# A change to a kernel

A Trainium2 kernel in raw Bass. Each change is traced through the code before it is run; then its result is given, and at the end why.

## The inputs

From the reference program:

~~~python
kernel_name = 'mk_seq_preln_d2_jaxref_r4_fa5cc8'
~~~

The reference program's inputs, by name, type and shape:

~~~text
L0_attn_hidden_states: float32 [16, 512, 256]
L0_attn_w_q: float32 [256, 256]
L0_attn_w_k: float32 [256, 256]
L0_attn_w_v: float32 [256, 256]
L0_attn_w_o: float32 [256, 256]
L0_ffn_fast_b: float32 [16, 16]
L0_ffn_w_fc: float32 [1024, 256]
L0_ffn_w_proj: float32 [256, 1024]
L0_ffn_u: float32 [1024, 16]
L0_ffn_v: float32 [16, 256]
L0_ffn_gate: float32 []
L1_attn_qkv_w: float32 [768, 256]
L1_attn_qkv_b: float32 [768]
L1_attn_out_w: float32 [256, 256]
L1_attn_out_b: float32 [256]
L1_ffn_W_in: float32 [2040, 256]
L1_ffn_b_in: float32 [2040]
L1_ffn_W_out: float32 [256, 2040]
~~~

## The kernel

This version passes the check below. Parts that the changes do not touch are left out, as marked.

~~~python
import concourse.bass as bass
from concourse import mybir
from contextlib import ExitStack
import numpy as np
F32 = mybir.dt.float32
F16 = mybir.dt.float16
ACT = mybir.ActivationFunctionType
ALU = mybir.AluOpType
AX = mybir.AxisListType
P = 128
B, S, D = 16, 512, 256
T = S // P
KD = D // P
H = 16
HD = D // H
HH = P // HD
G = 4
NG = H // G
QSCALE = HD ** -0.5
BLK = 256
F0 = 1024
M0 = F0 // P
PAR, DEPTH = 8, 7
NODES = 2 ** (DEPTH + 1) - 1
INNER = 2 ** DEPTH - 1
LEAVES = NODES - INNER
EPS = 1e-5
RANK = 16
HI, LO = 0, 1
QPART = [HI, HI, LO]
KPART = [HI, LO, HI]
SLOTS = len(QPART)
WS = 64.0
HALF = 64
MROW = SLOTS * HD
NMR = 3 * (S // BLK)
KROWS = MROW + NMR
PAIR = 2
PAIRS = B // PAIR
PHASES = 8
ATT = {0: 0, 1: 1, 4: 2, 5: 3}
NATT = len(ATT)
UNITS = PAIR * M0
TREES = PAIR * PAR
LEAD = 7
ROWS = G * NMR
def build(nc, t, out):
    ctx = ExitStack()
    with ctx:
        def sb(name, shape, dt=F32):
            return ctx.enter_context(nc.sbuf_tensor(name, shape, dt))
        def sem(name):
            return ctx.enter_context(nc.semaphore(name))
# ... lines 54 to 60 left out
        wfc = sb("wfc", [P, 2, KD, F0], F16)
        wpt = sb("wpt", [P, M0, D], F16)
        sclb = sb("sclb", [P, 2, D])
        win = sb("win", [P, 2, KD, PAR, NODES], F16)
# ... lines 65 to 80 left out
        probs = sb("probs", [P, 2, T, G, S])
# ... lines 82 to 95 left out
        pr = probs[:].rearrange("p a b c s -> p (a b c) s")
        rr = pr[:, 0:4, :]
        r2 = pr[:, 4:8, :]
        rhi = pr[:, 8:12, :].bitcast(F16).rearrange("p a (b s) -> p (a b) s", b=2)
        rlo = pr[:, 12:16, :].bitcast(F16).rearrange("p a (b s) -> p (a b) s", b=2)
        scaled = pr[:, 24:26, :]
# ... lines 102 to 108 left out
        def halves(q):
            return x[q][:].rearrange("p (a b) d -> p a (b d)", a=2)
        def flat(lo, hi):
            return pr[:, lo:hi, :].rearrange("p a s -> p (a s)")
# ... lines 113 to 115 left out
        raw_fc = oT[:, 0:NG, :].rearrange("p a s -> p (a s)").rearrange("p (k n) -> p k n", k=KD)
        raw_pr = vn[:].rearrange("p a t h d -> p (a t h d)")[:, 0:M0 * D].rearrange("p (k n) -> p k n", k=M0)
        raw_in = qst[:].rearrange("p q a s -> p (q a s)").bitcast(F32)[:, 0:KD * PAR * NODES].rearrange("p (k n) -> p k n", k=KD)
        raw_out = kst[:].rearrange("p q a s -> p (q a s)").bitcast(F32).rearrange("p (a l e) -> p a l e", a=PAR, l=2)
        onesf, onesp = h[:, 0, 0:P], h[:, 1, 0:P]
        ps = ctx.enter_context(nc.psum_tensor("ps", [P, 8, S], F32))
# ... lines 122 to 172 left out
        fc_ps = sem("fc_ps")
        relu_rd = sem("relu_rd")
        sq = sem("sq")
        sq_hi = sem("sq_hi")
        sq_lo = sem("sq_lo")
        lg_ps = sem("lg_ps")
        lg_act = sem("lg_act")
# ... lines 180 to 200 left out
        ALL_IN = 16 * (len(loads) - PAIR)
# ... lines 202 to 208 left out
        TERN = 18
        NORM = {0: 0, 1: 1, 2: 2, 4: 3, 3: 4, 5: 5, 6: 6, 7: 7}
        DONE = {0: 0, 2: 1, 1: 2, 3: 3, 4: 4, 5: 5, 6: 6, 7: 7}
        T_BANK = {0: (7, 6), 1: (7, 6), 2: (1, 7), 3: (6, 7), 4: (0, 1), 5: (6, 7), 6: (1, 7), 7: (7, 6)}
        Q_BANK = {0: (6, 7, 6, 7), 1: (6, 7, 7, 7), 4: (0, 1, 6, 7), 5: (7, 7, 7, 7)}
        V_BANK = {0: (6, 7), 1: (7, 7), 4: (0, 1), 5: (7, 7)}
        N_BANK = {0: (7, 7, 7, 7), 1: (7, 0, 1, 7), 4: (7, 7, 7, 7), 5: (7, 6, 7, 6)}
        A_BANK = {0: (7, 0), 1: (0, 1), 4: (7, 0), 5: (7, 6)}
        P_BANK = {0: (1, 0), 1: (7, 6), 4: (1, 0), 5: (7, 6)}
        FFN = {2: 0, 3: 1, 6: 2, 7: 3}
        NFFN = len(FFN)
        def group_at(ph, g):
            return NG if ph % 2 and g == 0 else g
        def nat_h(ph):
            return h2 if ph == 1 else h[:]
        row_bank = bank[7].bitcast(F16)[0:ROWS]
        def sel_at(a, leaf):
            return bank[leaf if a < TREES - 4 else 6 + leaf]
# ... lines 227 to 232 left out
            def load(q, wrap):
                sp.dma_start(x[q][:], t["x"][bass.ds(wrap * PAIR + q, 1)].rearrange("o (t p) d -> p (o t) d", p=P)).then_inc(x_in[q], 16)
# ... lines 235 to 240 left out
            def stack_up(n, ai, c):
                hf, (dst, slots) = c // 2, ((qst, QPART), (kst, KPART))[c % 2]
                for part in (HI, LO):
                    sp.wait_ge((qk_hi, qk_lo)[part], n * 4 + (c + 1))
                    for s in range(SLOTS):
                        if slots[s] == part:
                            for half in range(2):
                                sp.dma_start(dst[half * HALF + s * HD:half * HALF + (s + 1) * HD, ai % 2, hf * G:(hf + 1) * G, :],
                                             parts[half * HALF:(half + 1) * HALF, part, c, :]).then_inc(stack[hf], 16)
            def rows_up(n, ai, g):
                sp.wait_ge(mrow_sb, n * NG + (g + 1))
                for half in range(2):
                    sp.dma_start(qst[half * HALF + MROW:half * HALF + KROWS, ai % 2, 2 * g:2 * g + 2, :],
                                 nrow[half * (ROWS // 2):(half + 1) * (ROWS // 2), g % 2, :]).then_inc(mstack[g % 2], 16)
            def send(b, q):
                sp.wait_ge(x_upd, (b * PHASES + 6 + q) * 2 + 2)
                sp.dma_start(out[bass.ds(b * PAIR + q, 1)].rearrange("o (t p) d -> p (o t) d", p=P),
                             xs[q].rearrange("p a (b d) -> p (a b) d", b=2)).then_inc(y_out[q], 16)
            def replace(b, q):
                sp.wait_ge(ln_h, b * (PHASES * T) + (7 + q) * T)
                sp.dma_start(xs[q], halves(q)).then_inc(x_kept[q], 16)
                sp.wait_ge(x_kept[q], b * 16 + 16)
                if b + 1 < PAIRS:
                    load(q, b + 1)
            for c in range(4):
                stack_up(0, 0, c)
            rows_up(0, 0, 0)
            for b in range(PAIRS):
                more = b + 1 < PAIRS
                for ai in range(NATT):
                    n = b * NATT + ai
                    if ai % 2 == 0:
                        rows_up(n, ai, 1)
                        stack_up(n + 1, ai + 1, 0)
                        stack_up(n + 1, ai + 1, 1)
                        rows_up(n, ai, 2)
                        rows_up(n, ai, 3)
                        stack_up(n + 1, ai + 1, 2)
                        stack_up(n + 1, ai + 1, 3)
                        rows_up(n + 1, ai + 1, 0)
                    else:
                        for g in range(1, NG):
                            rows_up(n, ai, g)
                    if ai == 1:
                        for c in range(4):
                            stack_up(n + 1, ai + 1, c)
                        rows_up(n + 1, ai + 1, 0)
                sp.wait_ge(pv_step, b * (NATT * H) + NATT * H)
                replace(b, 0)
                replace(b, 1)
                n4 = (b + 1) * NATT
                if more:
                    stack_up(n4, 0, 0)
                    stack_up(n4, 0, 1)
                send(b, 0)
                if more:
                    stack_up(n4, 0, 2)
                    stack_up(n4, 0, 3)
                    rows_up(n4, 0, 0)
                send(b, 1)
            for q in range(PAIR):
                sp.wait_ge(y_out[q], 16 * PAIRS + 16)
            for q in range(PAIR):
                sp.wait_ge(x_in[q], 16 * PAIRS)
                sp.wait_ge(stack[q], (16 * 4 * SLOTS) * (PAIRS * NATT))
            sp.wait_ge(mstack[0], 64 * PAIRS * NATT)
        @block.gpsimd
        def _(pool):
            nc.gpsimd.memset(mhalf[:], -0.5).then_inc(pool_set, 1)
            nc.gpsimd.memset(zero[:], 0.0).then_inc(pool_set, 1)
            pool.wait_ge(pool_set, 2)
            pool.wait_ge(w_in, ALL_IN)
            def rstd_of(b, ph):
                pool.wait_ge(ln_mv, (b * PHASES + NORM[ph]) * 7 + 7)
                nc.gpsimd.tensor_tensor(rstd[:], vpe[:], mhalf[:], ALU.pow).then_inc(ln_rstd, 1)
            def qk_low(n, c):
                pool.wait_ge(qk_sb, n * 4 + (c + 1))
                nc.gpsimd.tensor_tensor(parts[:, LO, c, :], qk[:, c % 2, :], parts[:, HI, c, :], ALU.subtract).then_inc(qk_lo, 1)
            def split_maxima(n, l, g):
                u, k = g % 2, n * (4 * NG) + 4 * g
                pool.wait_ge(max_rd, n * (H * T) + (g + 1) * (G * T))
                a = nmax[:, u] if l == 0 else nmax[:, u, :, 0:1, :].to_broadcast([P, T * 2, 2, 2])
                nc.gpsimd.tensor_tensor(np_[:, u, :, 0], a, zero[:].to_broadcast([P, T * 2, 2, 2]), ALU.add).then_inc(msplit, 1)
                pool.wait_ge(msplit, k + 1)
                nc.gpsimd.tensor_tensor(nres[:, u], a, np_[:, u, :, 0], ALU.subtract).then_inc(msplit, 1)
                pool.wait_ge(msplit, k + 2)
                nc.gpsimd.tensor_tensor(np_[:, u, :, 1], nres[:, u], zero[:].to_broadcast([P, T * 2, 2, 2]), ALU.add).then_inc(msplit, 1)
                pool.wait_ge(msplit, k + 3)
                nc.gpsimd.tensor_tensor(np_[:, u, :, 2], nres[:, u], np_[:, u, :, 1], ALU.subtract).then_inc(msplit, 1)
            def add_bias(b, q):
                pool.wait_ge(ln_h, b * (PHASES * T) + (NORM[4 + q] + 1) * T)
                nc.gpsimd.tensor_tensor(x[q][:], x[q][:], bo[:].rearrange("p (o d) -> p o d", o=1).to_broadcast([P, T, D]),
                                        ALU.add).then_inc(xb_done, 1)
            def square(b, c):
                pool.wait_ge(relu_rd, b * UNITS + (c + 1))
                nc.gpsimd.tensor_tensor(r2[:, c % 4, :], rr[:, c % 4, :], rr[:, c % 4, :], ALU.mult).then_inc(sq, 1)
            def square_low(b, c):
                pool.wait_ge(sq_hi, b * UNITS + (c + 1))
                nc.gpsimd.tensor_tensor(rlo[:, c % M0, :], r2[:, c % 4, :], rhi[:, c % M0, :], ALU.subtract).then_inc(sq_lo, 1)
            def ffn_residual(b, q):
                for half in range(2):
                    pool.wait_ge(scl_mul, (b * PAIR + q) * 2 + (half + 1))
                    nc.gpsimd.tensor_tensor(halves(q)[:, half, :], scaled[:, half, :], halves(q)[:, half, :], ALU.add).then_inc(x_upd, 1)
            def attention_even(b, ph):
                n, l = b * NATT + ATT[ph], ph // 4
                if l:
                    rstd_of(b, 5)
                split_maxima(n, l, 1)
                qk_low(n + 1, 0)
                split_maxima(n, l, 2)
                qk_low(n + 1, 1)
                split_maxima(n, l, 3)
                if l:
                    add_bias(b, 0)
                qk_low(n + 1, 2)
                split_maxima(n + 1, l, 0)
                qk_low(n + 1, 3)
            def attention_odd(b, ph):
                n, l = b * NATT + ATT[ph], ph // 4
                split_maxima(n, l, 1)
                split_maxima(n, l, 2)
                split_maxima(n, l, 3)
                if l:
                    add_bias(b, 1)
                rstd_of(b, ph + 1)
            def leaf_low(b, a):
                for leaf, rows in ((0, INNER), (1, LEAVES)):
                    pool.wait_ge(mhi_sb, b * (2 * TREES) + (2 * a + leaf + 1))
                    nc.gpsimd.tensor_tensor(mlo[0:rows, a % 2, leaf, :], masked[0:rows, a % 2, leaf, :],
                                            mhi[0:rows, a % 2, leaf, :], ALU.subtract).then_inc(mlo_sb, 1)
            rstd_of(0, 0)
            for c in range(4):
                qk_low(0, c)
            split_maxima(0, 0, 0)
            rstd_of(0, 1)
            for b in range(PAIRS):
                more = b + 1 < PAIRS
                attention_even(b, 0)
                attention_odd(b, 1)
                for c in range(M0):
                    square(b, c)
                ffn_residual(b, 0)
                rstd_of(b, 4)
                rstd_of(b, 3)
                n2 = b * NATT + 2
                for c in range(4):
                    qk_low(n2, c)
                square(b, 8)
                square(b, 9)
                square_low(b, 8)
                for c in range(10, 15):
                    square(b, c)
                    square_low(b, c - 1)
                split_maxima(n2, 1, 0)
                square(b, 15)
                square_low(b, 14)
                square_low(b, 15)
                ffn_residual(b, 1)
                attention_even(b, 4)
                attention_odd(b, 5)
                n4 = (b + 1) * NATT
                for a in range(TREES):
                    if a == 5:
                        rstd_of(b, 7)
                    if more and a == 6:
                        rstd_of(b + 1, 0)
                    if more and a == 9:
                        qk_low(n4, 0)
                        qk_low(n4, 1)
                    if more and a == 10:
                        rstd_of(b + 1, 1)
                    if more and a == 11:
                        qk_low(n4, 2)
                        qk_low(n4, 3)
                    leaf_low(b, a)
                    if more and a == 14:
                        split_maxima(n4, 0, 0)
        @block.scalar
        def _(act):
            act.wait_ge(w_in, ALL_IN)
            nc.scalar.activation(wabs, raw_fc.rearrange("p k n -> p (k n)"), ACT.Abs).then_inc(abs_done, 1)
            act.wait_ge(mean_ps, 2)
            nc.scalar.activation(wabs, raw_pr.rearrange("p k n -> p (k n)"), ACT.Abs).then_inc(abs_done, 1)
            act.wait_ge(g1_ps, 2)
            nc.scalar.activation(g1, ps[0:RANK, 4:6, :].rearrange("p a s -> p (a s)"), ACT.Copy).then_inc(g1_sb, 1)
            for i, (raw, hi, lo) in enumerate(w_parts):
                if i == len(w_parts) - 1:
                    act.wait_ge(tern, TERN)
                nc.scalar.activation(hi, raw, ACT.Copy, scale=WS).then_inc(w_hi, 1)
            def hT_high(b, ph, k):
                act.wait_ge(hT_ps, (b * PHASES + NORM[ph]) * KD + (k + 1))
                nc.scalar.activation(hT[ph % 2][:, HI, k, :], bank[T_BANK[ph][k]], ACT.Copy).then_inc(hT_hi, 1)
            def qk_read(n, ph, c):
                l = ph // 4
                act.wait_ge(qk_ps, n * 4 + (c + 1))
                scale = (1.0 if c % 2 else QSCALE) / WS
                bias = bqk[:, c:c + 1] if l else 0.0
                src = bank[Q_BANK[ph][c]]
                nc.scalar.activation(parts[:, HI, c, :], src, ACT.Identity, scale=scale, bias=bias).then_inc(qk_hi, 1)
                if c >= 2:
                    act.wait_ge(qk_lo, n * 4 + (c - 1))
                nc.scalar.activation(qk[:, c % 2, :], src, ACT.Identity, scale=scale, bias=bias).then_inc(qk_sb, 1)
            def values(n, ph, j):
                act.wait_ge(v_ps, n * 2 + (j + 1))
                nc.scalar.activation(vn[:, ph % 2, 2 * j:2 * j + 2, :, 0:HD].rearrange("p t a d -> p (t a) d"),
                                     bank[V_BANK[ph][j]].rearrange("p (a d) -> p a d", d=HD), ACT.Copy, scale=1.0 / WS).then_inc(v_sb, 1)
            def row_read(n, g):
                act.wait_ge(mrow_ps, n * NG + (g + 1))
                if g >= 2:
                    act.wait_ge(mstack[g % 2], n * (2 * 32) + 32 * (g // 2))
                nc.scalar.activation(nrow[:, g % 2, :], row_bank[:, 0:S], ACT.Copy).then_inc(mrow_sb, 1)
            def out_read(n, ph, g):
                act.wait_ge(pv_step, n * H + (g + 1) * T)
                nc.scalar.activation(oT[:, group_at(ph, g), :], bank[6], ACT.Copy).then_inc(oT_sb, 1)
            def attn_high(n, ph, k):
                act.wait_ge(aT_ps, n * KD + (k + 1))
                nc.scalar.activation(hT[ph % 2][:, HI, k, :], bank[A_BANK[ph][k]], ACT.Copy).then_inc(aT_hi, 1)
            def exps(b, ph, s, hf):
                n, g = b * NATT + ATT[ph], s // G
                act.wait_ge(exp_ps, n * (2 * H) + (2 * s + hf + 1))
                if ph == 0 and s == 4 and hf == 1:
                    for q in range(PAIR):
                        act.wait_ge(y_out[q], b * 16 + 16)
                nc.scalar.activation(probs[:, g % 2, 2 * hf:2 * hf + 2, s % G, :],
                                     ps[:, 2 + 2 * hf:4 + 2 * hf, :], ACT.Exp).then_inc(exp_rd, 1)
            def attention_even(b, ph):
                n, nxt = b * NATT + ATT[ph], ph + 1
                for s in range(H):
                    exps(b, ph, s, 0)
                    if s % G == 3 and s > 3:
                        out_read(n, ph, s // G - 1)
                    exps(b, ph, s, 1)
                    if s % G == 1:
                        row_read(*((n, (s + 3) // G) if s < 13 else (n + 1, 0)))
                    if s == 0 and nxt == 1:
                        hT_high(b, nxt, 0)
                        hT_high(b, nxt, 1)
                    if s in (2, 3) and nxt == 1:
                        qk_read(n + 1, nxt, s - 2)
                    if s in (1, 2) and nxt == 5:
                        hT_high(b, nxt, s - 1)
                    if s in (3, 4) and nxt == 5:
                        qk_read(n + 1, nxt, s - 3)
                    if s in (7, 8) and nxt < 4:
                        values(n + 1, nxt, s - 7)
                    if s in (11, 12):
                        qk_read(n + 1, nxt, s - 9)
            def attention_odd(b, ph):
                n, nxt = b * NATT + ATT[ph], ph + 1
                for s in range(H):
                    exps(b, ph, s, 0)
                    if s == 3:
                        out_read(n - 1, ph - 1, NG - 1)
                    if s % G == 3 and s > 3:
                        out_read(n, ph, s // G - 1)
                    exps(b, ph, s, 1)
                    if s % G == 1 and s < 13:
                        row_read(n, (s + 3) // G)
                    if s in (8, 9):
                        attn_high(n - 1, ph - 1, s - 8)
                    if s == 14:
                        hT_high(b, nxt, 0)
                        hT_high(b, nxt, 1)
            def relu(b, c):
                act.wait_ge(fc_ps, b * UNITS + (c + 1))
                if c >= 4:
                    act.wait_ge(sq, b * UNITS + (c - 3))
                nc.scalar.activation(rr[:, c % 4, :], bank[2 + c % 2], ACT.Relu, scale=1.0 / WS).then_inc(relu_rd, 1)
            def square_high(b, c):
                act.wait_ge(sq, b * UNITS + (c + 1))
                nc.scalar.activation(rhi[:, c % M0, :], r2[:, c % 4, :], ACT.Copy).then_inc(sq_hi, 1)
            hT_high(0, 0, 0)
            hT_high(0, 0, 1)
            qk_read(0, 0, 0)
            qk_read(0, 0, 1)
            values(0, 0, 0)
            values(0, 0, 1)
            qk_read(0, 0, 2)
            qk_read(0, 0, 3)
            row_read(0, 0)
            for b in range(PAIRS):
                more = b + 1 < PAIRS
                attention_even(b, 0)
                attention_odd(b, 1)
                n1 = b * NATT + 1
                relu(b, 0)
                relu(b, 1)
                square_high(b, 0)
                relu(b, 2)
                square_high(b, 1)
                out_read(n1, 1, NG - 1)
                for c in range(3, M0):
                    relu(b, c)
                    square_high(b, c - 1)
                square_high(b, M0 - 1)
                attn_high(n1, 1, 0)
                attn_high(n1, 1, 1)
                n2 = b * NATT + 2
                hT_high(b, 4, 0)
                hT_high(b, 4, 1)
                qk_read(n2, 4, 0)
                qk_read(n2, 4, 1)
                hT_high(b, 3, 0)
                hT_high(b, 3, 1)
                qk_read(n2, 4, 2)
                qk_read(n2, 4, 3)
                relu(b, 8)
                relu(b, 9)
                square_high(b, 8)
                for c in range(10, UNITS):
                    relu(b, c)
                    square_high(b, c - 1)
                square_high(b, 15)
                row_read(n2, 0)
                attention_even(b, 4)
                attention_odd(b, 5)
                n3, n4 = b * NATT + 3, (b + 1) * NATT
                for a in range(TREES):
                    for leaf, rows in ((1, LEAVES), (0, INNER)):
                        if leaf:
                            act.wait_ge(lg_ps, b * (2 * TREES) + (2 * a + 2))
                            if a >= 2:
                                act.wait_ge(masked_sb, b * (2 * TREES) + 2 * (a - 1))
                        else:
                            act.wait_ge(dec_sb, b * TREES + (a + 1))
                        nc.scalar.activation(actv[0:rows, a % 2, leaf, :], bank[2 + leaf][0:rows], ACT.Silu, scale=1.0 / WS,
                                             bias=bin_[0:rows, a % PAR, leaf:leaf + 1]).then_inc(lg_act, 1)
                    if a == 1:
                        out_read(n3, 5, NG - 1)
                    if a == 3:
                        attn_high(n3, 5, 0)
                        attn_high(n3, 5, 1)
                    if a == 6:
                        hT_high(b, 7, 0)
                        hT_high(b, 7, 1)
                    if more and a == 8:
                        hT_high(b + 1, 0, 0)
                        hT_high(b + 1, 0, 1)
                    if more and a == 9:
                        qk_read(n4, 0, 0)
                        qk_read(n4, 0, 1)
                    if more and a == 10:
                        values(n4, 0, 0)
                        values(n4, 0, 1)
                    if more and a == 11:
                        qk_read(n4, 0, 2)
                        qk_read(n4, 0, 3)
                    for leaf, rows in ((0, INNER), (1, LEAVES)):
                        act.wait_ge(masked_sb, b * (2 * TREES) + (2 * a + leaf + 1))
                        nc.scalar.activation(mhi[0:rows, a % 2, leaf, :], masked[0:rows, a % 2, leaf, :], ACT.Copy).then_inc(mhi_sb, 1)
                if more:
                    row_read(n4, 0)
        @block.vector
        def _(dve):
            dve.wait_ge(w_in, ALL_IN)
            nc.vector.memset(onesf, 1.0 / D).then_inc(ones_set, 1)
            nc.vector.memset(onesp, 1.0 / F0).then_inc(ones_set, 1)
            nc.vector.tensor_scalar_mul(bqk[:, 0:4:2], bqk[:, 0:4:2], QSCALE).then_inc(ones_set, 1)
            nc.vector.tensor_scalar_mul(binw[:], bin_[:], WS).then_inc(ones_set, 1)
            v3 = lambda a, k, w: a[:, 0:k * w].rearrange("p (k n) -> p k n", k=k)
            bc = lambda a, k, w: a[:, 0:w].rearrange("p (o n) -> p o n", o=1).to_broadcast([P, k, w])
            dve.wait_ge(mean_ps, 2)
            nc.vector.tensor_scalar_max(scl, ps[:, 0:2, :].rearrange("p a s -> p (a s)"), 1e-5).then_inc(tern, 1)
            dve.wait_ge(tern, 1)
            nc.vector.tensor_scalar_mul(hlf, scl, 0.5).then_inc(tern, 1)
            nc.vector.tensor_scalar_mul(nhl, scl, -0.5).then_inc(tern, 1)
            dve.wait_ge(tern, 3)
            nc.vector.tensor_tensor(v3(tgt, KD, F0), raw_fc, bc(hlf, KD, F0), ALU.is_gt).then_inc(tern, 1)
            nc.vector.tensor_tensor(v3(tlt, KD, F0), raw_fc, bc(nhl, KD, F0), ALU.is_lt).then_inc(tern, 1)
            dve.wait_ge(tern, 5)
            nc.vector.tensor_tensor(v3(tgt, KD, F0), v3(tgt, KD, F0), v3(tlt, KD, F0), ALU.subtract).then_inc(tern, 1)
            dve.wait_ge(tern, 6)
            nc.vector.tensor_tensor(v3(tgt, KD, F0), v3(tgt, KD, F0), raw_fc, ALU.subtract).then_inc(tern, 1)
            dve.wait_ge(tern, 7)
            nc.vector.tensor_tensor(raw_fc, raw_fc, v3(tgt, KD, F0), ALU.add).then_inc(tern, 1)
            dve.wait_ge(tern, 8)
            nc.vector.tensor_tensor(raw_fc, raw_fc, bc(scl, KD, F0), ALU.mult).then_inc(tern, 1)
            dve.wait_ge(mean_ps, 3)
            for i in range(2):
                nc.vector.tensor_scalar_max(sclb[:, i, :], bank[2][:, 0:D], 1e-5).then_inc(tern, 1)
            dve.wait_ge(tern, 11)
            nc.vector.tensor_scalar_mul(hlf[:, 0:D], sclb[:, 0, :], 0.5).then_inc(tern, 1)
            nc.vector.tensor_scalar_mul(nhl[:, 0:D], sclb[:, 0, :], -0.5).then_inc(tern, 1)
            dve.wait_ge(tern, 13)
            nc.vector.tensor_tensor(v3(tgt, M0, D), raw_pr, bc(hlf, M0, D), ALU.is_gt).then_inc(tern, 1)
            nc.vector.tensor_tensor(v3(tlt, M0, D), raw_pr, bc(nhl, M0, D), ALU.is_lt).then_inc(tern, 1)
            dve.wait_ge(tern, 15)
            nc.vector.tensor_tensor(wpt[:], v3(tgt, M0, D), v3(tlt, M0, D), ALU.subtract).then_inc(tern, 1)
            dve.wait_ge(tern, 16)
            nc.vector.memset(vn[:], 1.0).then_inc(vn_set, 1)
            for k in range(KD):
                dve.wait_ge(low_ps, 2 * (k + 1))
                nc.vector.scalar_tensor_tensor(
                    raw_fc[:, k, :], ps[:, [0, 6][k]:[0, 6][k] + 2, :].rearrange("p a s -> p (a s)"), gate[:, 0:1],
                    raw_fc[:, k, :], ALU.mult, ALU.add).then_inc(tern, 1)
            dve.wait_ge(tern, TERN)
            for i, (raw, hi, lo) in enumerate(w_parts):
                dve.wait_ge(w_hi, i + 1)
                nc.vector.scalar_tensor_tensor(lo, raw, WS, hi, ALU.mult, ALU.subtract).then_inc(w_lo, 1)
            def stats_of(q, tt):
                nc.vector.bn_stats(stats[:, tt, :], x[q][:, tt, :]).then_inc(ln_stats, 1)
            def arrived(b, q):
                dve.wait_ge(x_in[q], b * 16 + 16)
                for tt in range(T):
                    stats_of(q, tt)
            def moments(b, ph):
                m = b * PHASES + NORM[ph]
                even, odd = stats[:, :, 0:3], stats[:, :, 3:6]
                dve.wait_ge(ln_stats, m * T + T)
                nc.vector.tensor_tensor(mean[:], even[:, :, 1], odd[:, :, 1], ALU.add).then_inc(ln_mv, 1)
                nc.vector.tensor_tensor(dif[:], even[:, :, 1], odd[:, :, 1], ALU.subtract).then_inc(ln_mv, 1)
                nc.vector.tensor_tensor(vpe[:], even[:, :, 2], odd[:, :, 2], ALU.add).then_inc(ln_mv, 1)
                dve.wait_ge(ln_mv, m * 7 + 3)
                nc.vector.tensor_scalar(mean[:], mean[:], 0.5, None, ALU.mult).then_inc(ln_mv, 1)
                nc.vector.tensor_tensor(dif[:], dif[:], dif[:], ALU.mult).then_inc(ln_mv, 1)
                nc.vector.tensor_scalar(vpe[:], vpe[:], 1.0 / D, EPS, ALU.mult, ALU.add).then_inc(ln_mv, 1)
                dve.wait_ge(ln_mv, m * 7 + 6)
                nc.vector.scalar_tensor_tensor(vpe[:], dif[:], 0.25, vpe[:], ALU.mult, ALU.add).then_inc(ln_mv, 1)
            def normalise(b, ph):
                dve.wait_ge(ln_rstd, b * PHASES + (NORM[ph] + 1))
                for tt in range(T):
                    nc.vector.tensor_scalar(h[:, tt, :], x[ph % 2][:, tt, :], mean[:, tt:tt + 1], rstd[:, tt:tt + 1],
                                            ALU.subtract, ALU.mult).then_inc(ln_h, 1)
            def hT_low(b, ph, k):
                dve.wait_ge(hT_hi, (b * PHASES + NORM[ph]) * KD + (k + 1))
                nc.vector.tensor_tensor(hT[ph % 2][:, LO, k, :], bank[T_BANK[ph][k]], hT[ph % 2][:, HI, k, :], ALU.subtract).then_inc(hT_lo, 1)
            def values(n, ph, j):
                dve.wait_ge(v_ps, n * 2 + (j + 1))
                nc.vector.scalar_tensor_tensor(
                    vn[:, ph % 2, 2 * j:2 * j + 2, :, 0:HD],
                    bank[V_BANK[ph][j]].rearrange("p (t a d) -> p t a d", t=2, d=HD), 1.0 / WS,
                    bv[:].rearrange("p (o a d) -> p o a d", o=1, d=HD).to_broadcast([P, 2, H, HD]), ALU.mult, ALU.add).then_inc(v_sb, 1)
            def maxima(n, l, e, tts):
                u, half, slot = e // G % 2, e % 2, e % G // 2
                for tt in tts:
                    dve.wait_ge(max_ps, n * (H * T) + (T * e + tt + 1))
                    if l == 0:
                        nc.vector.tensor_reduce(nmax[:, u, 2 * tt + half, :, slot], bank[tt % 2].rearrange("p (a s) -> p a s", s=BLK),
                                                AX.X, ALU.max, negate=True).then_inc(max_rd, 1)
                    else:
                        nc.vector.tensor_reduce(nmax[:, u, 2 * tt + half, 0, slot:slot + 1], bank[tt % 2],
                                                AX.X, ALU.max, negate=True).then_inc(max_rd, 1)
            def natural(n, ph, tt):
                nat = bank[N_BANK[ph][tt]].rearrange("p (a c) -> p a c", c=2 * HD)
                dve.wait_ge(nat_ps, n * T + (tt + 1))
                nc.vector.reciprocal(rden[:, tt, :], nat[:, :, HD]).then_inc(rden_sb, 1)
                dve.wait_ge(rden_sb, n * T + (tt + 1))
                nc.vector.tensor_tensor(nat_h(ph)[:, tt, :].rearrange("p (a d) -> p a d", d=HD), nat[:, :, 0:HD],
                                        rden[:, tt, :].rearrange("p (a o) -> p a o", o=1).to_broadcast([P, H, HD]),
                                        ALU.mult).then_inc(attn_sb, 1)
            def attn_low(n, ph, k):
                dve.wait_ge(aT_hi, n * KD + (k + 1))
                nc.vector.tensor_tensor(hT[ph % 2][:, LO, k, :], bank[A_BANK[ph][k]], hT[ph % 2][:, HI, k, :], ALU.subtract).then_inc(aT_lo, 1)
            def attn_residual(b, ph, half):
                q = ph % 2
                dve.wait_ge(proj_ps, (b * NATT + ATT[ph]) * 2 + (half + 1))
                if ph // 4 == 1:
                    dve.wait_ge(xb_done, b * PAIR + (q + 1))
                nc.vector.scalar_tensor_tensor(halves(q)[:, half, :], bank[P_BANK[ph][half]], 1.0 / WS, halves(q)[:, half, :],
                                               ALU.mult, ALU.add).then_inc(x_upd, 1)
            def stats_after(b, ph, half):
                q = ph % 2
                dve.wait_ge(x_upd, (b * PHASES + DONE[ph]) * 2 + (half + 1))
                stats_of(q, 2 * half)
                stats_of(q, 2 * half + 1)
            def ffn_scale(b, q):
                for half in range(2):
                    dve.wait_ge(acc_ps, (b * NFFN + q) * 2 + (half + 1))
                    nc.vector.tensor_tensor(scaled[:, half, :], bank[4 + half], sclb[:].rearrange("p a d -> p (a d)"), ALU.mult).then_inc(scl_mul, 1)
            def tree_residual(b, q):
                dve.wait_ge(x_kept[q], b * 16 + 16)
                for half in range(2):
                    dve.wait_ge(acc_ps, (b * NFFN + 2 + q) * 2 + (half + 1))
                    nc.vector.scalar_tensor_tensor(xs[q][:, half, :], bank[4 + half], 1.0 / WS, xs[q][:, half, :],
                                                   ALU.mult, ALU.add).then_inc(x_upd, 1)
            def square_low(b, c):
                dve.wait_ge(sq_hi, b * UNITS + (c + 1))
                nc.vector.tensor_tensor(rlo[:, c % M0, :], r2[:, c % 4, :], rhi[:, c % M0, :], ALU.subtract).then_inc(sq_lo, 1)
            def attention_even(b, ph):
                n, l, nxt = b * NATT + ATT[ph], ph // 4, ph + 1
                for s in range(H):
                    ahead = (n, l, s + LEAD) if s + LEAD < H else (n + 1, l, s + LEAD - H)
                    maxima(*ahead, (0, 1))
                    if s == 0 and l:
                        stats_after(b, 3, 0)
                        stats_after(b, 3, 1)
                    if s == 1 and l:
                        normalise(b, 5)
                    if s == 1 and not l:
                        hT_low(b, nxt, 0)
                    if s in (2, 3) and l:
                        hT_low(b, nxt, s - 2)
                    if s in (8, 9) and l:
                        values(n + 1, nxt, s - 8)
                    maxima(*ahead, (2, 3))
                    if s == 1 and not l:
                        hT_low(b, nxt, 1)
                    if s == 0 and l:
                        moments(b, 5)
            def attention_odd(b, ph):
                n, l, nxt = b * NATT + ATT[ph], ph // 4, ph + 1
                for s in range(H):
                    if s + LEAD < H:
                        maxima(n, l, s + LEAD, (0, 1))
                    if s in (4, 5):
                        natural(n - 1, ph - 1, s - 4)
                    if s in (7, 8):
                        natural(n - 1, ph - 1, s - 5)
                    if s in (9, 10):
                        attn_low(n - 1, ph - 1, s - 9)
                    if s in (11, 12):
                        attn_residual(b, ph - 1, s - 11)
                        stats_after(b, ph - 1, s - 11)
                    if s == 12:
                        moments(b, nxt)
                        normalise(b, nxt)
                    if s == 15:
                        hT_low(b, nxt, 0)
                        hT_low(b, nxt, 1)
                    if s + LEAD < H:
                        maxima(n, l, s + LEAD, (2, 3))
            arrived(0, 0)
            moments(0, 0)
            normalise(0, 0)
            hT_low(0, 0, 0)
            hT_low(0, 0, 1)
            for e in range(LEAD):
                maxima(0, 0, e, range(T))
            arrived(0, 1)
            moments(0, 1)
            normalise(0, 1)
            for b in range(PAIRS):
                more = b + 1 < PAIRS
                attention_even(b, 0)
                attention_odd(b, 1)
                n1 = b * NATT + 1
                square_low(b, 0)
                square_low(b, 1)
                for tt in range(3):
                    natural(n1, 1, tt)
                square_low(b, 2)
                natural(n1, 1, 3)
                for c in range(3, M0):
                    square_low(b, c)
                ffn_scale(b, 0)
                attn_low(n1, 1, 0)
                attn_low(n1, 1, 1)
                stats_after(b, 2, 0)
                stats_after(b, 2, 1)
                moments(b, 4)
                attn_residual(b, 1, 0)
                attn_residual(b, 1, 1)
                normalise(b, 4)
                stats_after(b, 1, 0)
                stats_after(b, 1, 1)
                hT_low(b, 4, 0)
                hT_low(b, 4, 1)
                moments(b, 3)
                normalise(b, 3)
                n2 = b * NATT + 2
                hT_low(b, 3, 0)
                hT_low(b, 3, 1)
                values(n2, 4, 0)
                values(n2, 4, 1)
                lead = [(e, tt) for e in range(LEAD) for tt in (0, 2)]
                for i, (e, tt) in enumerate(lead):
                    if i == len(lead) - 1:
# ... lines 808 to 812 left out
                def lead_tiles(i):
                    e, tt = lead[i]
                    maxima(n4, 0, e, (tt, tt + 1))
# ... lines 816 to 875 left out
        def _(pe):
# ... lines 877 to 884 left out
            pe.wait_ge(abs_done, 2)
            for k in range(M0):
                i = mm(bank[2][:, 0:D], onesp, wabs[:, k * D:(k + 1) * D], start=k == 0, stop=k == M0 - 1)
            i.then_inc(mean_ps, 1)
            for j in range(2):
# ... lines 890 to 898 left out
            PRODUCTS = ((HI, HI), (LO, HI), (HI, LO))
            def by_weight(out_ps, w, col, width, src, arrive=None):
                for k in range(KD):
                    if arrive:
                        arrive(k)
                    for i, (a, c) in enumerate(PRODUCTS):
                        ins = mm(out_ps, w[:, a, k, col:col + width], src[:, c, k, :], start=k + i == 0, stop=k == KD - 1 and i == 2)
                return ins
            def by_token(out_ps, w, tt, src):
                for k in range(KD):
                    for i, (a, c) in enumerate(PRODUCTS):
                        ins = mm(out_ps, src[:, c, k, tt * P:(tt + 1) * P], w[:, a, k, :], start=k + i == 0, stop=k == KD - 1 and i == 2)
                return ins
            def transposed(b, ph, k):
                m = b * PHASES + NORM[ph]
                pe.wait_ge(ln_h, m * T + T)
                for tt in range(T):
                    i = nc.tensor.transpose(bank[T_BANK[ph][k]][:, tt * P:(tt + 1) * P], h[:, tt, k * P:(k + 1) * P], idf[:])
                i.then_inc(hT_ps, 1)
            def hT_read(b, ph, k):
                pe.wait_ge(hT_hi, (b * PHASES + NORM[ph]) * KD + (k + 1))
                pe.wait_ge(hT_lo, (b * PHASES + NORM[ph]) * KD + (k + 1))
            def qk_unit(n, ph, c, part=None):
                l, out_ps = ph // 4, bank[Q_BANK[ph][c]]
                for k in range(KD):
                    if part in (None, k):
                        for i, (a, d) in enumerate(PRODUCTS):
                            ins = mm(out_ps, (wq, wk)[c % 2][l][:, a, k, c // 2 * P:c // 2 * P + P], hT[ph % 2][:, d, k, :],
                                     start=k + i == 0, stop=k == KD - 1 and i == 2)
                if part in (None, KD - 1):
                    ins.then_inc(qk_ps, 1)
            def v_unit(n, ph, j, part=None):
                l = ph // 4
                for i in range(2):
                    if part in (None, i):
                        ins = by_token(bank[V_BANK[ph][j]][:, i * D:(i + 1) * D], wv[l], 2 * j + i, hT[ph % 2])
                if part in (None, 1):
                    ins.then_inc(v_ps, 1)
            def maxima(n, ai, e, tt, first=True):
                v = T * e + tt
                if first and e % (2 * G) == 0 and tt == 0:
                    pe.wait_ge(stack[e // (2 * G)], n * (16 * 4 * SLOTS) + 16 * 4 * SLOTS)
                if first or v >= 2:
                    pe.wait_ge(max_rd, n * (H * T) + (v - 1))
                lo, hi = e % 2 * HALF, e % 2 * HALF + MROW
                mm(bank[tt % 2], qst[lo:hi, ai % 2, e // 2, tt * P:(tt + 1) * P], kst[lo:hi, ai % 2, e // 2, :],
                   start=True, stop=True).then_inc(max_ps, 1)
            def maxima_rows(n, g):
                pe.wait_ge(msplit, n * (4 * NG) + 4 * (g + 1))
                for tt in range(T):
                    i = nc.tensor.transpose(row_bank[:, tt * P:(tt + 1) * P], npart[:, g % 2, tt, :], idb[:])
                i.then_inc(mrow_ps, 1)
            def scores(n, ai, s, kt):
                lo, hi = s % 2 * HALF, s % 2 * HALF + KROWS
                i = mm(bank[2 + kt], kst[lo:hi, ai % 2, s // 2, kt * P:(kt + 1) * P], qst[lo:hi, ai % 2, s // 2, :], start=True, stop=True)
                if kt % 2:
                    i.then_inc(exp_ps, 1)
# ... lines 956 to 968 left out
            def natural(n, ph, tt):
                for g in range(NG):
                    i = nc.tensor.transpose(bank[N_BANK[ph][tt]][:, g * P:(g + 1) * P], oT[:, group_at(ph, g), tt * P:(tt + 1) * P], idf[:])
                i.then_inc(nat_ps, 1)
            def attn_T(n, ph, k):
                for tt in range(T):
                    i = nc.tensor.transpose(bank[A_BANK[ph][k]][:, tt * P:(tt + 1) * P], nat_h(ph)[:, tt, k * P:(k + 1) * P], idf[:])
                i.then_inc(aT_ps, 1)
            def projected(n, ph, half):
                for i in range(2):
                    ins = by_token(bank[P_BANK[ph][half]][:, i * D:(i + 1) * D], wo[ph // 4], 2 * half + i, hT[ph % 2])
                ins.then_inc(proj_ps, 1)
# ... lines 981 to 1060 left out
            def attention_odd(b, ph):
                ai, nxt = ATT[ph], ph + 1
                n = b * NATT + ai
                for s in range(H):
                    ahead = (n, ai, s + LEAD) if s + LEAD < H else None
                    if s % G == 0:
                        g = s // G
                        pe.wait_ge(mstack[g % 2], n * (2 * 32) + 32 * (g // 2 + 1))
                    pair_of_tiles(b, ph, n, ahead, s, 0)
                    split = s in (0, 1, 2, 5)
                    values_of = (n - 1, ai - 1, NG - 1, s) if s < G else (n, ai, s // G - 1, s % G)
                    weighted(*values_of, (0,) if split else (0, 1))
                    pair_of_tiles(b, ph, n, ahead, s, 1)
                    if split:
                        weighted(*values_of, (1,))
                    if s == 1:
                        maxima_rows(n, 1)
                    if s == 3:
                        pe.wait_ge(mrow_sb, n * NG + 2)
                        pe.wait_ge(oT_sb, n * NG)
                        natural(n - 1, ph - 1, 0)
                    if s == 4:
                        pe.wait_ge(attn_sb, (n - 1) * T + 1)
                        natural(n - 1, ph - 1, 1)
                    if s == 5:
                        pe.wait_ge(attn_sb, (n - 1) * T + 2)
                        maxima_rows(n, 2)
                    if s == 6:
                        pe.wait_ge(mrow_sb, n * NG + 3)
                        natural(n - 1, ph - 1, 2)
                    if s == 7:
                        pe.wait_ge(attn_sb, (n - 1) * T + 3)
                        natural(n - 1, ph - 1, 3)
                    if s == 8:
                        pe.wait_ge(attn_sb, (n - 1) * T + T)
                        attn_T(n - 1, ph - 1, 0)
                    if s == 9:
                        pe.wait_ge(max_rd, n * (H * T) + H * T)
                        attn_T(n - 1, ph - 1, 1)
                        pe.wait_ge(aT_lo, (n - 1) * KD + 1)
                        maxima_rows(n, 3)
                    if s == 10:
                        pe.wait_ge(aT_hi, (n - 1) * KD + KD)
                        pe.wait_ge(aT_lo, (n - 1) * KD + KD)
                        projected(n - 1, ph - 1, 0)
                    if s == 11:
                        projected(n - 1, ph - 1, 1)
                    if s == 14:
                        pe.wait_ge(mrow_sb, n * NG + NG)
                        transposed(b, nxt, 0)
                        transposed(b, nxt, 1)
            def hidden(b, c):
                if c not in (0, 1):
                    pe.wait_ge(relu_rd, b * UNITS + (c - 1))
                arrive = None
                if c % M0 == 0:
                    def arrive(k):
                        hT_read(b, 2 + c // M0, k)
                by_weight(bank[2 + c % 2], wfc, c % M0 * P, P, hT[c // M0], arrive).then_inc(fc_ps, 1)
            def project(b, c):
                k = c % M0
                pe.wait_ge(sq_lo, b * UNITS + (c + 1))
                for tt in range(T):
                    for part in (rhi, rlo):
                        i = mm(bank[4 + tt // 2][:, tt % 2 * D:(tt % 2 + 1) * D], part[:, k, tt * P:(tt + 1) * P], wpt[:, k, :],
                               start=k == 0 and tt % 2 == 0 and part is rhi, stop=k == M0 - 1 and part is rlo, skip_group_check=True)
                    if k == M0 - 1 and tt % 2:
                        i.then_inc(acc_ps, 1)
            def logits(b, a):
                if a >= 1:
                    pe.wait_ge(lg_act, b * (2 * TREES) + 2 * a)
                for leaf, rows in ((0, INNER), (1, LEAVES)):
                    arrive = None
                    if a % PAR == 0 and leaf == 0:
                        def arrive(k):
                            hT_read(b, 6 + a // PAR, k)
                    by_weight(bank[2 + leaf][0:rows], win[:, :, :, a % PAR, :], leaf * INNER, rows, hT[a // PAR], arrive).then_inc(lg_ps, 1)
            def select(b, a):
                pe.wait_ge(dec_sb, b * TREES + (a + 1))
                if a >= 1:
                    pe.wait_ge(masked_sb, b * (2 * TREES) + 2 * a)
                for leaf, rows in ((0, INNER), (1, LEAVES)):
                    mm(sel_at(a, leaf)[0:rows], anc[:, leaf * INNER:leaf * INNER + rows], dec[0:INNER, a % 2, :],
                       start=True, stop=True).then_inc(sel_ps, 1)
            def tree_sum(b, a):
                c = a % PAR
                for leaf, rows in ((0, INNER), (1, LEAVES)):
                    pe.wait_ge(mlo_sb, b * (2 * TREES) + (2 * a + leaf + 1))
                    for tt in range(T):
                        for j, (part, w) in enumerate(((mhi, HI), (mhi, LO), (mlo, HI))):
                            i = mm(bank[4 + tt // 2][:, tt % 2 * D:(tt % 2 + 1) * D], part[0:rows, a % 2, leaf, tt * P:(tt + 1) * P],
                                   wout[0:rows, w, c, leaf, :], start=c == 0 and leaf == 0 and j == 0 and tt % 2 == 0,
                                   stop=c == PAR - 1 and leaf == 1 and j == 2, skip_group_check=True)
                        if c == PAR - 1 and leaf == 1 and tt % 2:
                            i.then_inc(acc_ps, 1)
# ... lines 1156 to 1176 left out
            for b in range(PAIRS):
                more = b + 1 < PAIRS
                attention_even(b, 0)
                attention_odd(b, 1)
                n1, n2 = b * NATT + 1, b * NATT + 2
                weighted(n1, 1, NG - 1, 0)
                hidden(b, 0)
                weighted(n1, 1, NG - 1, 1)
                hidden(b, 1)
                weighted(n1, 1, NG - 1, 2)
                hidden(b, 2)
                weighted(n1, 1, NG - 1, 3)
                project(b, 0)
                hidden(b, 3)
                project(b, 1)
                pe.wait_ge(oT_sb, n1 * NG + NG)
                natural(n1, 1, 0)
                natural(n1, 1, 1)
                natural(n1, 1, 2)
                hidden(b, 4)
                project(b, 2)
                pe.wait_ge(attn_sb, n1 * T + 1)
                natural(n1, 1, 3)
                for c in range(5, M0):
                    hidden(b, c)
                    project(b, c - 2)
                project(b, 6)
                project(b, 7)
                pe.wait_ge(attn_sb, n1 * T + T)
                attn_T(n1, 1, 0)
                attn_T(n1, 1, 1)
                pe.wait_ge(aT_hi, n1 * KD + KD)
                pe.wait_ge(aT_lo, n1 * KD + KD)
                projected(n1, 1, 0)
                projected(n1, 1, 1)
                transposed(b, 4, 0)
                transposed(b, 4, 1)
# ... lines 1214 to 1231 left out
                def lead_tiles(n, ai, i):
                    e, tt = lead[i]
                    maxima(n, ai, e, tt)
                    maxima(n, ai, e, tt + 1)
# ... lines 1236 to 1238 left out
                project(b, 8)
                for c in range(11, UNITS):
                    lead_tiles(n2, 2, 2 * (c - 11) + 2)
                    hidden(b, c)
                    lead_tiles(n2, 2, 2 * (c - 11) + 3)
                    project(b, c - 2)
                    if c == UNITS - 1:
                        pe.wait_ge(qk_sb, n2 * 4 + 4)
                        maxima_rows(n2, 0)
# ... lines 1248 to 1330 left out
def bits(c):
    return c.astype(np.float16).view(np.uint16)
# ... lines 1333 to 1352 left out
def by_feature(w):
    return w.reshape(-1, H // HH, HH // 2, 2, HD).transpose(0, 1, 3, 4, 2).reshape(-1, D)
def kernel(**inp):
# ... lines 1356 to 1380 left out
    for name, v in data.items():
        arrays[f"in_{name}"] = np.ascontiguousarray(v)
        t[name] = nc.dram_tensor(f"in_{name}", v.shape, mybir.dt.from_np(v.dtype), kind="ExternalInput").ap()
    out = nc.dram_tensor("out_0", (B, S, D), F32, kind="ExternalOutput").ap()
# ... lines 1385 to 1388 left out
~~~

## The check

Each version is built for the chip and then run in the instruction-level simulator with its race detector on. The run must end, and the outputs must be finite and agree with the reference within bounds. A version can fail by a data race, a semaphore race, a deadlock, NaN or inf, wrong values, a read of memory that it has not written, or a refusal by the build. The simulator fills memory that was never written with NaN and refuses most reads of bytes that still belong to an earlier tile.

## Change 1, to the kernel above

~~~diff
--- before.py
+++ after.py
@@ -333,8 +333,11 @@
                                         ALU.add).then_inc(xb_done, 1)
             def square(b, c):
                 pool.wait_ge(relu_rd, b * UNITS + (c + 1))
+                if c >= 4:
+                    pool.wait_ge(sq_lo, b * UNITS + (c - 3))
                 nc.gpsimd.tensor_tensor(r2[:, c % 4, :], rr[:, c % 4, :], rr[:, c % 4, :], ALU.mult).then_inc(sq, 1)
             def square_low(b, c):
+                pool.wait_ge(sq, b * UNITS + (c + 1))
                 pool.wait_ge(sq_hi, b * UNITS + (c + 1))
                 nc.gpsimd.tensor_tensor(rlo[:, c % M0, :], r2[:, c % 4, :], rhi[:, c % M0, :], ALU.subtract).then_inc(sq_lo, 1)
             def ffn_residual(b, q):
@@ -507,8 +510,8 @@
                     act.wait_ge(sq, b * UNITS + (c - 3))
                 nc.scalar.activation(rr[:, c % 4, :], bank[2 + c % 2], ACT.Relu, scale=1.0 / WS).then_inc(relu_rd, 1)
             def square_high(b, c):
-                act.wait_ge(sq, b * UNITS + (c + 1))
-                nc.scalar.activation(rhi[:, c % M0, :], r2[:, c % 4, :], ACT.Copy).then_inc(sq_hi, 1)
+                act.wait_ge(relu_rd, b * UNITS + (c + 1))
+                nc.scalar.activation(rhi[:, c % M0, :], rr[:, c % 4, :], ACT.Square).then_inc(sq_hi, 1)
             hT_high(0, 0, 0)
             hT_high(0, 0, 1)
             qk_read(0, 0, 0)
@@ -523,16 +526,11 @@
                 attention_even(b, 0)
                 attention_odd(b, 1)
                 n1 = b * NATT + 1
-                relu(b, 0)
-                relu(b, 1)
-                square_high(b, 0)
-                relu(b, 2)
-                square_high(b, 1)
-                out_read(n1, 1, NG - 1)
-                for c in range(3, M0):
+                for c in range(M0):
                     relu(b, c)
-                    square_high(b, c - 1)
-                square_high(b, M0 - 1)
+                    square_high(b, c)
+                    if c == 2:
+                        out_read(n1, 1, NG - 1)
                 attn_high(n1, 1, 0)
                 attn_high(n1, 1, 1)
                 n2 = b * NATT + 2
@@ -544,13 +542,9 @@
                 hT_high(b, 3, 1)
                 qk_read(n2, 4, 2)
                 qk_read(n2, 4, 3)
-                relu(b, 8)
-                relu(b, 9)
-                square_high(b, 8)
-                for c in range(10, UNITS):
+                for c in range(M0, UNITS):
                     relu(b, c)
-                    square_high(b, c - 1)
-                square_high(b, 15)
+                    square_high(b, c)
                 row_read(n2, 0)
                 attention_even(b, 4)
                 attention_odd(b, 5)
@@ -714,6 +708,7 @@
                     nc.vector.scalar_tensor_tensor(xs[q][:, half, :], bank[4 + half], 1.0 / WS, xs[q][:, half, :],
                                                    ALU.mult, ALU.add).then_inc(x_upd, 1)
             def square_low(b, c):
+                dve.wait_ge(sq, b * UNITS + (c + 1))
                 dve.wait_ge(sq_hi, b * UNITS + (c + 1))
                 nc.vector.tensor_tensor(rlo[:, c % M0, :], r2[:, c % 4, :], rhi[:, c % M0, :], ALU.subtract).then_inc(sq_lo, 1)
             def attention_even(b, ph):
~~~

### Trace

1. The diff, hunk by hunk.
 - Pool `square`: adds a wait on `sq_lo` for c >= 4, ahead of the write of `r2[c % 4]`.
 - Pool `square_low`: adds a wait on `sq` ahead of the read of `r2` and `rhi`.
 - ScalarE `square_high`: waits on `relu_rd` instead of `sq`, reads `rr[c % 4]` instead of `r2[c % 4]`, and uses `ACT.Square` instead of `ACT.Copy`; it still writes `rhi[c % M0]`.
 - ScalarE first half: order becomes relu(c), square_high(c) for c = 0..7, with `out_read` after c == 2.
 - ScalarE second half: the same pairing for c = 8..15.
 - DVE `square_low`: adds a wait on `sq`.

2. `square_high` as an instruction. The input is fp32 SBUF, the output fp16 SBUF, one tensor in and one out. The Trainium skill lists `Square` among the ScalarE functions and gives it a budget of 1 ULP. `rr` is written by relu(c) under `relu_rd`, which `act.wait_ge(relu_rd, b * UNITS + (c + 1))` awaits, so the same-engine read after write is covered.

3. Values. `r2` is still rr*rr in fp32 from Pool, `rhi` is fp16 of the ScalarE square, and `rlo` is r2 - rhi. A last-bit difference in the square, even one that rounds `rhi` to its neighbour, goes into `rlo`. The sum keeps the precision; the projection reads both parts.

4. Does `square_low` still see a finished `r2`? Formerly `sq_hi` implied `sq`. That link is gone, as `square_high` no longer waits for Pool. On DVE (c = 0..7) `dve.wait_ge(sq, b * UNITS + (c + 1))` replaces it; on Pool (c = 8..15) `pool.wait_ge(sq, ...)` does. For c = 0, b = 0 the wait is sq >= 1, for c = 15 it is 16, and for b = 1, c = 8 it is 25, each equal to the increment of square(c). Pool is the only incrementer of `sq`.

5. Is `rr` overwritten too early? relu(c) rewrites slot c % 4, read by square(c-4) and now by square_high(c-4). The first is held by `act.wait_ge(sq, b * UNITS + (c - 3))`: relu(4) waits for 1, relu(15) for 12. The second is earlier on ScalarE: square_high(c-1) waited for relu(c-1) to complete, which stands behind square_high(c-4) in that strict FIFO queue. Both readers are clear before the write.

6. Is `r2` overwritten too early? square(c) rewrites slot c % 4, last read by square_low(c-4). Square(4) waits for sq_lo >= 1, square(8) for 5, square(15) for 12. ScalarE no longer reads `r2` at all, so no other reader exists in this stage.

7. Can the new `sq_lo` wait block Pool? First half: square(4) needs DVE square_low(0), which needs sq 1 and sq_hi 1, both early. Square(6) needs DVE square_low(2), queued behind natural(n1,1,0..2). Those need PE `natural`, which follows project(1) and `oT_sb`; `oT_sb` needs `out_read`, after square_high(2), which needs only relu(2) and hence hidden(2). `out_read` needs weighted(n1,1,3,3), issued after hidden(2), and hidden(2) needs relu_rd 1. Nothing there needs square(4). Square(7) needs square_low(3), behind natural(3); PE issues that after hidden(4) and project(2), with hidden(4) needing relu_rd 3 and project(2) needing sq_lo 3. No cycle appears.
 Second half on Pool: square 8, 9, low 8, then square c and low c-1. Square(12) needs low(8), already queued; square(13) needs low(9); square(14) low(10); square(15) low(11), queued at the trip c = 12. Each needed entry stands ahead in the queue.

8. Is `sq_lo` ambiguous with two producers? DVE raises it for 0..7, Pool for 8..15. Pool square_low(8) waits for sq_hi 9, which follows relu(8) and hidden(8). Pool itself queued square(8) first, waiting for 5 of the DVE's increments. For the values to mix, Pool's low(8) would have to pass DVE low(7). PE issues project(7) at the end of the first half, waiting for sq_lo 8, ahead of the second half's hidden units; hidden(8) itself lies in lines left out. Pool's ffn_residual(b,0) before square(8) also waits on `scl_mul`, which DVE raises in `ffn_scale(b, 0)` after its square_low loop. That printed line orders all DVE increments before Pool's.

9. `rhi` reuse: square_high(8) rewrites slot 0, read by DVE square_low(0) and project(0). ScalarE now skips the `sq` wait, but relu(8) waits for fc_ps. Independently, ScalarE reads attn_high(n1,...) through `aT_ps`, and PE issues that after project(7), which waited for sq_lo 8; PE matmuls complete in order. So both readers are done.

10. The new wait in `square_high` dropped ScalarE's wait for sq 16 after c = 15. The last wait is now relu(15)'s sq >= 12. Who on ScalarE then writes `rr`? `exps` of phase 4, s = 0..3, hf = 0, writes pr rows s and 4 + s, thus rr[s] and r2[s], read by square(12 + s) and square_low(12 + s). Does something else order these?
 - PE project(13) waits for sq_lo 14 and precedes maxima_rows(n2, 0) at c == 15. ScalarE's `row_read(n2, 0)` waits for that mrow_ps before `attention_even(b, 4)`. So squares 12 and 13 and their lows are done before s = 0 and 1.
 - For s = 2 and 3, ScalarE has run exps(s = 0, hf = 1), which waits for scores in banks 4 and 5. Those banks hold the project accumulation until project(15), and a score with start=True there before project(15) would destroy it, so it follows PE's wait for sq_lo 16. The exact PE lines are in a part left out; the bank use fixes the order. Pool low(15) waits for sq 16, so squares 14 and 15 are covered.
 
11. The first half's dropped wait, sq 8: the next ScalarE writer of `rr` is relu(8), guarded by sq >= 5, and relu(9..11) by 6..8. Closed.

12. First writes of rr, r2, rhi and rlo over old `probs` group 2: relu(0) waits for hidden(0), issued after PE's weighted of group 2 (s = 12..15 of the odd phase). square_high(0) follows relu(0), and square(0) waits for relu_rd 1. For the following batch pair the same PE order applies.

13. `out_read` after square_high(2): it reads bank 6 under pv_step and still precedes relu(3). PE hidden(3) needs only relu_rd 2. The bank 2/3 hand-over in `hidden` still waits for relu_rd c-1, and square_high no longer involves a bank at all.

14. Weighing. No fault was met. The riskiest place is the lost sq 16 wait before phase 4's `exps` overwrites `rr`; the path through `pe.wait_ge(sq_lo, b * UNITS + (c + 1))` in `project`, with `square_low` behind `square` on Pool, closes it. A remaining doubt lies in PE lines not printed. The forecast is a pass.

Verdict before the run: it passes the check (chance of passing: 90 in 100).

### Result

The version passed the check.

## Why change 1 passed

A near version failed with a data race:

~~~text
RaceCondition: Single-core race (core 0)
READ(probs) without proper synchronization with prior op WRITE(probs) which is Pool instruction #67, but this READ is only synchronized with Pool instructions through #64.
Prior Instruction I-1729 :  PL TensorTensor wait:S[sq_lo]>=5 out=[dt.float32@probs_set+2048:[[16384, 128], [1, 512]]] in=[dt.float32@probs_set:[[16384, 128], [1, 512]], dt.float32@probs_set:[[16384, 128], [1, 512]]] op=AluOpType.mult  update:S[sq]++1
[cut]
~~~

From that version to this one:

~~~diff
--- before.py
+++ after.py
@@ -338,4 +338,5 @@
                 nc.gpsimd.tensor_tensor(r2[:, c % 4, :], rr[:, c % 4, :], rr[:, c % 4, :], ALU.mult).then_inc(sq, 1)
             def square_low(b, c):
+                pool.wait_ge(sq, b * UNITS + (c + 1))
                 pool.wait_ge(sq_hi, b * UNITS + (c + 1))
                 nc.gpsimd.tensor_tensor(rlo[:, c % M0, :], r2[:, c % 4, :], rhi[:, c % M0, :], ALU.subtract).then_inc(sq_lo, 1)
~~~

The place most easily broken is Pool's `square_low`, which reads `r2[:, c % 4, :]` just after Pool's own `square` wrote it. In the original kernel `square_high` waited on `sq` and raised `sq_hi`, so `pool.wait_ge(sq_hi, ...)` also proved that the square had finished.

The change makes ScalarE square `rr` itself under `relu_rd`, and `sq_hi` now says nothing about `r2`. `pool.wait_ge(sq, b * UNITS + (c + 1))` restores the link.

The near version lacks only that line. Its message names a Pool multiply with `wait:S[sq_lo]>=5` and output at `probs_set+2048`. Since c - 3 = 5 gives c = 8, and 2048 elements are four rows of 512, this is `square(0, 8)` writing `r2[0]`. The reader is cut from the message, but the added wait stands only in Pool's `square_low`, and the Pool call that reads `r2[0]` as `square(0, 8)` left it is `square_low(0, 8)`, issued after `square(b, 9)`. It was synchronized only through Pool instruction #64, short of #67.

The deciding rule comes from the message and the one-line repair: the race detector does not count Pool program order as synchronization. The Trainium skill's GPSIMD page likewise says that consecutive Pool instructions are not a barrier, though its stale case is a different core's partitions. Here both operands start at partition 0, so each core rereads its own partitions; the near version on a chip was not run.

The trace in hindsight. The forecast was right. No step that bears on the verdict is false. Step 13 slips where it says that `square_high` no longer involves a bank: before the change it read `r2` in SBUF, so it never touched a bank. Step 4 decided it: it saw that `sq_hi` formerly implied `sq`, that the link was gone, and that the added `sq` wait replaces it with the right counts, 1, 16 and 25. It did not say why Pool's own queue order is not enough; the near version's message supplies that. Step 10 leaned on PE lines left out, inferring from banks 4 and 5 that phase 4's `exps` for s = 2 and 3 come after `project(15)`; the clean run settles that for the simulator. Step 7's search for a cycle is likewise borne out by the run ending.

To carry over. When a consumer stops waiting on a semaphore and still raises its own, check every reader that relied on the transitive order, including a reader on the same Pool queue as the writer.
